# Layer 0 software pipeline deepened: longer lags between the tensor, scalar and vector stages, with the closing x1 steps moved to match

A Trainium2 kernel in raw Bass, reviewed for correctness before it was run.

## The reference

~~~python
import numpy as np
import jax
import jax.numpy as jnp
def _softmax(x, axis=-1):
    return jax.nn.softmax(x, axis=axis)
def _gelu(x):
    return jax.nn.gelu(x, approximate=True)
def _silu(x):
    return jax.nn.silu(x)
def _sigmoid(x):
    return jax.nn.sigmoid(x)
def _layernorm(x, axis=-1, eps=1e-05):
    m = jnp.mean(x, axis=axis, keepdims=True)
    v = jnp.var(x, axis=axis, keepdims=True)
    return (x - m) / jnp.sqrt(v + eps)
def _scatter_add(tgt, idx, src, axis=0):
    return tgt.at[idx].add(src)
def _segment_sum(src, seg, n):
    return jax.ops.segment_sum(src, seg, n)
kernel_name = 'mk_gnn_preln_d2_gnn_r8_8382cb'
def setup_inputs(seed: int=0):
    np.random.seed(seed)
    _w = jnp.asarray
    def _rec_inputs():
        import jax
        import jax.numpy as jnp
        _gk = jax.random.key(seed)
        x = -0.0003713 + 1 * jax.random.normal(jax.random.fold_in(_gk, 1), (12500, 128), jnp.float32)
        _s = jax.random.randint(jax.random.fold_in(_gk, 2), (200000,), 0, 12500, jnp.int32)
        _d = jax.random.randint(jax.random.fold_in(_gk, 3), (200000,), 0, 12500, jnp.int32)
        _loop = jnp.arange(12500, dtype=jnp.int32)
        src = jnp.concatenate([_s, _d, _loop])
        dst = jnp.concatenate([_d, _s, _loop])
        _o = jnp.argsort(dst, stable=True)
        src = src[_o]
        dst = dst[_o]
        edge_attr_64 = -8.16379e-05 + 0.999858 * jax.random.normal(jax.random.fold_in(_gk, 12), (412500, 64), jnp.float32)
        edge_weight = -0.000492943 + 0.999642 * jax.random.normal(jax.random.fold_in(_gk, 14), (412500,), jnp.float32)
        return (x, src, dst, edge_attr_64, edge_weight)
    x, src, dst, edge_attr_64, edge_weight = _rec_inputs()
    def _L0_gnn_setup():
        import jax, jax.numpy as jnp
        import numpy as np
        N_NODES = 12500
        N_EDGES = 200000
        NODE_D = 128
        EDGE_D = 64
        OUT_D = 128
        key = jax.random.key(seed)
        ks = jax.random.split(key, 10)
        node_features = jax.random.normal(ks[0], (N_NODES, NODE_D), dtype=jnp.float32)
        edge_features = jax.random.normal(ks[1], (N_EDGES, EDGE_D), dtype=jnp.float32)
        src = jax.random.randint(ks[2], (N_EDGES,), 0, N_NODES, dtype=jnp.int64 if jax.config.jax_enable_x64 else jnp.int32)
        dst = jax.random.randint(ks[3], (N_EDGES,), 0, N_NODES, dtype=jnp.int64 if jax.config.jax_enable_x64 else jnp.int32)
        def lin(k, out_d, in_d):
            s = 1.0 / np.sqrt(in_d)
            kw, kb = jax.random.split(k)
            w = jax.random.uniform(kw, (out_d, in_d), minval=-s, maxval=s, dtype=jnp.float32)
            b = jax.random.uniform(kb, (out_d,), minval=-s, maxval=s, dtype=jnp.float32)
            return (w, b)
        W_msg_w, W_msg_b = lin(ks[4], OUT_D, NODE_D + EDGE_D)
        W_msg2_w, W_msg2_b = lin(ks[5], OUT_D, OUT_D)
        W_apply_w, W_apply_b = lin(ks[6], OUT_D, OUT_D + NODE_D)
        return {'node_features': node_features, 'edge_features': edge_features, 'src': src, 'dst': dst, 'W_msg_w': W_msg_w, 'W_msg_b': W_msg_b, 'W_msg2_w': W_msg2_w, 'W_msg2_b': W_msg2_b, 'W_apply_w': W_apply_w, 'W_apply_b': W_apply_b}
    _L0_gnn_all = _L0_gnn_setup()
    _L0_gnn_in = {k: v for k, v in _L0_gnn_all.items() if k in ('W_msg_w', 'W_msg_b', 'W_msg2_w', 'W_msg2_b', 'W_apply_w', 'W_apply_b')}
    del _L0_gnn_all
    def _L1_gnn_setup():
        import jax, jax.numpy as jnp
        import numpy as np
        EPS = 1e-09
        LN_EPS = 1e-05
        def _proj_normalize(v):
            return v / (jnp.linalg.norm(v, axis=-1, keepdims=True) + EPS)
        N, E, Fin, Fout = (6250, 75000, 128, 128)
        key = jax.random.key(seed)
        ks = jax.random.split(key, 8)
        x = jax.random.normal(ks[0], (N, Fin), jnp.float32)
        edge_index = jax.random.randint(ks[1], (2, E), 0, N, dtype=jnp.int64)
        edge_weight = jax.random.normal(ks[2], (E,), jnp.float32)
        W_self = jax.random.normal(ks[3], (Fin, Fout), jnp.float32) / np.sqrt(Fin)
        b_self = jnp.zeros((Fout,), jnp.float32)
        W_nb = jax.random.normal(ks[4], (Fin, Fout), jnp.float32) / np.sqrt(Fin)
        b_nb = jnp.zeros((Fout,), jnp.float32)
        gamma = jnp.ones((Fout,), jnp.float32)
        beta = jnp.zeros((Fout,), jnp.float32)
        return dict(x=x, edge_index=edge_index, edge_weight=edge_weight, W_self=W_self, b_self=b_self, W_nb=W_nb, b_nb=b_nb, gamma=gamma, beta=beta)
    _L1_gnn_all = _L1_gnn_setup()
    _L1_gnn_in = {k: v for k, v in _L1_gnn_all.items() if k in ('W_self', 'b_self', 'W_nb', 'b_nb', 'gamma', 'beta')}
    del _L1_gnn_all
    return {'x': x, 'src': src, 'dst': dst, 'edge_attr_64': edge_attr_64, 'edge_weight': edge_weight, 'L0_gnn_W_msg_w': _L0_gnn_in['W_msg_w'], 'L0_gnn_W_msg_b': _L0_gnn_in['W_msg_b'], 'L0_gnn_W_msg2_w': _L0_gnn_in['W_msg2_w'], 'L0_gnn_W_msg2_b': _L0_gnn_in['W_msg2_b'], 'L0_gnn_W_apply_w': _L0_gnn_in['W_apply_w'], 'L0_gnn_W_apply_b': _L0_gnn_in['W_apply_b'], 'L1_gnn_W_self': _L1_gnn_in['W_self'], 'L1_gnn_b_self': _L1_gnn_in['b_self'], 'L1_gnn_W_nb': _L1_gnn_in['W_nb'], 'L1_gnn_b_nb': _L1_gnn_in['b_nb'], 'L1_gnn_gamma': _L1_gnn_in['gamma'], 'L1_gnn_beta': _L1_gnn_in['beta']}
def reference(x, src, dst, edge_attr_64, edge_weight, L0_gnn_W_msg_w, L0_gnn_W_msg_b, L0_gnn_W_msg2_w, L0_gnn_W_msg2_b, L0_gnn_W_apply_w, L0_gnn_W_apply_b, L1_gnn_W_self, L1_gnn_b_self, L1_gnn_W_nb, L1_gnn_b_nb, L1_gnn_gamma, L1_gnn_beta):
    import jax
    import jax.numpy as jnp
    def _L0_gnn_ref(node_features, edge_features, src, dst, W_msg_w, W_msg_b, W_msg2_w, W_msg2_b, W_apply_w, W_apply_b):
        import jax, jax.numpy as jnp
        import numpy as np
        N_NODES = 12500
        N_EDGES = 200000
        NODE_D = 128
        EDGE_D = 64
        OUT_D = 128
        n_nodes = node_features.shape[0]
        x = jnp.concatenate([node_features[src], edge_features], axis=1)
        m = jax.nn.relu(x @ W_msg_w.T + W_msg_b)
        m = jax.nn.relu(m @ W_msg2_w.T + W_msg2_b)
        msum = jax.ops.segment_sum(m, dst, num_segments=n_nodes)
        cnt = jax.ops.segment_sum(jnp.ones((m.shape[0],), m.dtype), dst, num_segments=n_nodes)
        h_neigh = msum / jnp.maximum(cnt, 1.0)[:, None]
        out = jnp.concatenate([node_features, h_neigh], axis=1) @ W_apply_w.T + W_apply_b
        return out
    def _L1_gnn_ref(x, edge_index, edge_weight, W_self, b_self, W_nb, b_nb, gamma, beta):
        import jax, jax.numpy as jnp
        import numpy as np
        EPS = 1e-09
        LN_EPS = 1e-05
        def _proj_normalize(v):
            return v / (jnp.linalg.norm(v, axis=-1, keepdims=True) + EPS)
        N = x.shape[0]
        src, tgt = (edge_index[0], edge_index[1])
        seg_max = jax.ops.segment_max(edge_weight, tgt, num_segments=N)
        ew = jnp.exp(edge_weight - seg_max[tgt])
        denom = jax.ops.segment_sum(ew, tgt, num_segments=N)
        alpha = ew / denom[tgt]
        agg = jax.ops.segment_sum(alpha[:, None] * x[src], tgt, num_segments=N)
        agg = _proj_normalize(agg)
        self_feat = x @ W_self + b_self
        nb_feat = agg @ W_nb + b_nb
        comb = _proj_normalize(0.5 * (self_feat + nb_feat))
        mu = jnp.mean(comb, axis=-1, keepdims=True)
        var = jnp.var(comb, axis=-1, keepdims=True)
        out = (comb - mu) / jnp.sqrt(var + LN_EPS) * gamma + beta
        return out
    edge_index = jnp.stack([src, dst])
    h = jnp.maximum(_layernorm(x, axis=-1), 0.0)
    x = x + _L0_gnn_ref(h, edge_attr_64, src, dst, L0_gnn_W_msg_w, L0_gnn_W_msg_b, L0_gnn_W_msg2_w, L0_gnn_W_msg2_b, L0_gnn_W_apply_w, L0_gnn_W_apply_b)
    h = jnp.maximum(_layernorm(x, axis=-1), 0.0)
    x = x + _L1_gnn_ref(h, edge_index, edge_weight, L1_gnn_W_self, L1_gnn_b_self, L1_gnn_W_nb, L1_gnn_b_nb, L1_gnn_gamma, L1_gnn_beta)
    return x
_drawn_inputs = setup_inputs
def setup_inputs(seed=0):
    import zlib
    import numpy as np
    out = dict(_drawn_inputs(seed))
    spreads = {'L1_gnn_b_self': (0.0, 0.1),
     'L1_gnn_b_nb': (0.0, 0.1),
     'L1_gnn_gamma': (1.0, 0.2),
     'L1_gnn_beta': (0.0, 0.1)}
    factors = {'edge_attr_64': 8.0,
     'L0_gnn_W_msg_w': 4.356,
     'L0_gnn_W_msg_b': 29.882,
     'L0_gnn_W_msg2_b': 5.969,
     'edge_weight': 5.272}
    for name, (base, spread) in spreads.items():
        noise = np.random.default_rng([zlib.crc32(name.encode()), seed]).standard_normal(out[name].shape)
        drawn = base * np.exp(spread * noise) if base else spread * noise
        out[name] = jnp.asarray(drawn.astype(out[name].dtype))
    for name, factor in factors.items():
        out[name] = (out[name] * factor).astype(out[name].dtype)
    return out
~~~

## The kernel before

This version passed the check below.

Parts that the change does not touch are left out, as marked.

~~~python
import concourse.bass as bass
from concourse import mybir
from contextlib import ExitStack
F32 = mybir.dt.float32
BF16 = mybir.dt.bfloat16
I32 = mybir.dt.int32
ALU = mybir.AluOpType
ACT = mybir.ActivationFunctionType
AX = mybir.AxisListType
ds = bass.ds
P = 128
N = 12500
E = 412500
DE = 64
G = 4
T = -(-E // (P * G)) * G
EP = T * P
NG = T // G
NBODY = NG // 8
NPOOL = -(-NG // 8)
NPAIR = -(-NPOOL // 2)
NTF, NREST = divmod(N, P)
NBATCH = -(-(N + P) // (P * G))
NT = NBATCH * G
NP = NT * P
LEN = EP // P
PARTS = 8
FINAL = [min(T, (E - N + (c + 1) * G * P - 1) // P + 1) for c in range(NBATCH)]
X1_AT = -(-FINAL[0] // G) + 3
LAST_BODIES = X1_AT // 8
BIG = 3.4028234e38
LN_EPS = 1e-5
NORM_EPS = 1e-9
FILLS = -(-T // 512)
WS = ["wn", "wa1", "w2", "wa2", "wself", "wnb"]
BS = ["b_msg", "b2", "b_apply", "b_self", "b_nb", "gamma", "beta"]
def gnn(nc, x, edge_t, src_ring, dst_halo, dst_tiles, tile_base, weight_flat, mats, we, rows, out):
    p_table = nc.dram_tensor("p_table", (NP, P), F32, kind="Internal").ap()
    h_table = nc.dram_tensor("h_table", (NP, P), F32, kind="Internal").ap()
    ht_rows = nc.dram_tensor("ht_rows", (NBATCH * P, G * P), F32, kind="Internal").ap()
    self_rows = nc.dram_tensor("self_rows", (NP, P), F32, kind="Internal").ap()
    coef_flat = [nc.dram_tensor(n, (EP,), F32, kind="Internal").ap() for n in ("inv_flat", "alpha_flat")]
    with ExitStack() as ctx:
        def sb(name, shape, dt=F32):
            return ctx.enter_context(nc.sbuf_tensor(name, shape, dt))
        def sem(name):
            return ctx.enter_context(nc.semaphore(name))
        acc = sb("acc", [P, NP])
        xq = sb("xq", [P, NT, P])
        work = sb("work", [P, (10 * G + T // P + 1) * P])
        dloc = sb("dloc", [P, T])
        coef = sb("coef", [P, T])
        base = sb("base", [P, T], I32)
        rows_ring = sb("rows_ring", [P, 8 * G, P])
        idx = sb("idx", [P, 2, 16 * G], I32)
        onehot = sb("onehot", [P, 2, G * P])
        wmat = sb("wmat", [P, len(WS), P])
        we_sb = sb("we_sb", [2 * DE, P])
        brow = sb("brow", [P, len(BS), P])
        ident = sb("ident", [P, P])
        iota = sb("iota", [P, 2 * P])
        ones_b = sb("ones_b", [P, P], BF16)
        bias3 = sb("bias3", [P, 4, P], BF16)
        onec = sb("onec", [P, 1])
        zeroc = sb("zeroc", [P, 1])
        eps = sb("eps", [P, 1])
        unit_eps = sb("unit_eps", [P, 1])
        stat6 = sb("stat6", [P, NT, 6])
# ... lines 69 to 115 left out
        banks = [ctx.enter_context(nc.psum_tensor(f"bank{i}", [P, G * P], F32)) for i in range(8)]
# ... lines 117 to 120 left out
        wide = [onehot[:, :, :].rearrange("p n f -> p (n f)")[:, 0:768], *(work[:, 6144 + 768 * n:6912 + 768 * n] for n in range(3))]
        hot_slots.append([[slot[:, 384 * (j // 2) + 128 * (j % 2):384 * (j // 2) + 128 + 256 * (j % 2)] for j in range(G)] for slot in wide])
        names = """weights_loaded counts_in_loaded soft_in_loaded tile_arrays_loaded pad_zeroed constants_made
            vector_order pool_order pool_turns vector_turns
# ... lines 125 to 127 left out
            scalars_staged scalars_turned coef_filled sums_zeroed0 dloc_ready x_reloaded
            counts_made m1t_in_psum m1t_ready m2_in_psum m2_ready onehot0_ready sums0_in_psum sums0_added
            ht_loaded pre_in_psum pre_added x1_in_psum x1_added var1_ready root1_ready scale1_ready h2_ready sums_zeroed1
            h2_turned h2t_ready self_in_psum self_ready
# ... lines 132 to 134 left out
        S = {n: sem(n) for n in names}
# ... lines 136 to 141 left out
        block = ctx.enter_context(nc.Block())
        def later(c, lag=1):
            return not isinstance(c, int) or c >= lag
        def each(eng, count, body):
            body(0)
            with eng.Fori(1, count) as c:
                body(c)
        def rounds(eng, body, slots, lag=0):
            for c in range(slots):
                body(c, c, 0)
            with eng.Fori(1, NBATCH // slots) as i:
                for h in range(slots):
                    body(slots * i + h, h, i)
            for c in range(NBATCH // slots * slots, NBATCH + lag):
                body(c, c % slots, c // slots)
        def pairs(eng, body, lag=0):
            rounds(eng, body, 2, lag)
        def used(slots, h):
            return (NBATCH - 1 - h) // slots + 1
        def has(c, lag=0):
            return not isinstance(c, int) or 0 <= c - lag < NBATCH
        def before(c, h, i):
            return c - 1, 1 - h, (i if h else i - 1)
        def bodies(eng, body, between=(), beside=None):
            between = dict(between)
            body(0)
            at = 1
            for stop in [*sorted(between), PRE]:
                for i in range(at, stop):
                    body(i)
                at = stop
                if stop in between:
                    between[stop]()
            beside = beside or body
            for i in range(PRE, PRE + NBATCH):
                beside(i)
            for i in range(PRE + NBATCH, NPOOL + 1):
                body(i)
        def closing(i, k, step):
            if isinstance(i, int) and i >= LAST_BODIES:
                step(8 * i + k - X1_AT)
        def live(i, k, lag):
            return not isinstance(i, int) or 0 <= 8 * i + k - lag < NG
        class Order:
            def __init__(self, eng, s):
                self.eng, self.s, self.start, self.n = eng, s, 0, 0
            def mark(self, ins):
                self.n += 1
                ins.then_inc(self.s, 1)
                return self.start + self.n
            def after(self, value):
                self.eng.wait_ge(self.s, value)
            def link(self, ins):
                self.n += 1
                ins.then_inc(self.s, 1)
                self.eng.wait_ge(self.s, self.start + self.n)
            def rounds(self, body, slots):
                start = self.start + self.n
                def counted(c, h, i):
                    self.start, self.n = start + c, 0
                    body(c, h, i)
                    assert self.n == 1
                rounds(self.eng, counted, slots)
                self.start, self.n = start + NBATCH, 0
        CHUNKS1 = [*(range(c, c + 2) for c in range(0, 20, 2)), *(range(c, c + 1) for c in range(20, NBATCH))]
        def columns(arr, chunk):
            return arr[:, chunk[0] * G:(chunk[-1] + 1) * G]
        STRIDE = 4
        at_step = [1 + STRIDE * (n + 1) for n in range(11)]
        PRE = at_step[-1] + 6
        PARTS0 = [range(c, min(c + 3, NBATCH)) for c in range(0, NBATCH, 3)]
        @block.sync
        def _(sp):
            def tiled(table, t0, t1):
                return table[t0 * P:t1 * P, :].rearrange("(t p) f -> p t f", p=P)
            def table_rows(table, c):
                return table[ds(c * (G * P), G * P), :].rearrange("(t p) f -> p t f", p=P)
            def load_x(n):
                t0, t1 = PARTS0[n][0] * G, min((PARTS0[n][-1] + 1) * G, NTF)
# ... lines 221 to 255 left out
            def loads0(i):
                edges0(i, i - PRE if isinstance(i, int) and 0 <= i - PRE < NBATCH else None)
            def load_pre(c):
                if later(c):
                    sp.wait_ge(S["pre_added"], c)
                sp.dma_start(ht_in, ht_rows[ds(c * P, P), :]).then_inc(S["ht_loaded"], 16)
                if not isinstance(c, int) or c < NBATCH - 1:
                    sp.dma_start(xq[:, ds(c * G, G), :], table_rows(x, c)).then_inc(S["x_reloaded"], 16)
                else:
                    sp.dma_start(xq[:, NTF - 1, :], x[(NTF - 1) * P:NTF * P, :]).then_inc(S["x_reloaded"], 16)
                    sp.dma_start(xq[0:NREST, NTF, :], x[NTF * P:N, :]).then_inc(S["x_reloaded"], 16)
            def edges0(i, beside=None):
                for chunk in range(4 * i, min(4 * i + 4, -(-NG // 2))):
                    if chunk >= 4:
                        sp.wait_ge(S["m1t_in_psum"], 2 * chunk - 6)
                    sp.dma_start(ef_ring[chunk % 4], edge_t[chunk, :, :]).then_inc(S2["edges_loaded"][chunk % 4], 16)
                if i >= 2 and i % 2 == 0 and i // 2 + 1 < NPAIR:
                    sp.wait_ge(S["m1t_in_psum"], 8 * i)
                    load_idx(0, i // 2 + 1)
# ... lines 275 to 286 left out
            def reuse_x():
                sp.wait_ge(S["pad_zeroed"], 2)
                stage_scalars(1)
                loads0(PRE)
            for stop, what in ((2, load_soft), (at_step[-1] + 1, lambda: store_scalars(1)), (PRE, reuse_x)):
                for i in range(at, stop):
                    loads0(i)
# ... lines 294 to 303 left out
            def next_idx(i):
                if i >= 2 and i % 2 == 0 and i // 2 + 1 < NPAIR:
                    sp.wait_ge(S["sums1_in_psum"], 8 * i)
                    load_idx(1, i // 2 + 1)
# ... lines 308 to 334 left out
            for c in range(4):
                load_self(c)
            for i in range(NBATCH + 2, NPOOL):
                next_idx(i)
            ahead = 14
# ... lines 340 to 349 left out
        def _(pool):
# ... lines 351 to 362 left out
            def gather(layer, table, i):
# ... lines 364 to 368 left out
                for h in range(2):
                    for k in range(4):
                        if later(i):
                            pool.wait_ge(used, 8 * i + 4 * h + k - 7)
                        if h + k == 0 or later(i):
                            pool.sem_inc(S["pool_turns"], 1)
                        if not live(i, 4 * h + k, 0):
                            break
                        for j in range(G):
# ... lines 378 to 396 left out
        def _(act):
# ... lines 398 to 416 left out
                if 0 <= c - 2 < NBATCH:
                    c2 = c - 2
                    act.wait_ge(S["p_in_psum"], c2 + 1)
                    if c2 >= 2:
                        act.wait_ge(S2["p_stored"][h], 16 * (c2 // 2))
                    act.activation(p_out[h], ps_m1t[h][:, :], ACT.Copy).then_inc(S["p_ready"], 1)
            root0(0)
            for n, part in enumerate(PARTS0):
                if n + 1 < len(PARTS0):
                    root0(n + 1)
                for c in part:
                    table_p(c)
            table_p(NBATCH)
            table_p(NBATCH + 1)
            def fill(n):
                for q in range(FILLS):
                    act.wait_ge(S["scalars_turned"], n * FILLS + q + 1)
                    width = min(512, T - 512 * q)
                    act.activation(coef[:, 512 * q:512 * q + width], ps_m1t[q % 2][:, 0:width], ACT.Copy).then_inc(S["coef_filled"], 1)
            def clear(a, z):
                act.activation(acc[:, a:z], zeroc[:, :].to_broadcast([P, z - a]), ACT.Copy).then_inc(S["sums_zeroed0"], 1)
            act.wait_ge(S["limits0_made"], 1)
            clear(0, LEN + 2)
            act.wait_ge(S["counts_made"], 1)
            clear(LEN + 2, 2 * LEN + 2)
            clear(3 * LEN + 2, NP)
            act.wait_ge(S["dloc_ready"], 1)
            act.wait_ge(S["scalars_stored"], 16)
            clear(2 * LEN + 2, 3 * LEN + 2)
            fill(0)
            def layer0(i):
                for k in range(8):
                    if live(i, k, 0):
                        g, slot = 8 * i + k, k % 2
                        act.wait_ge(S["m1t_in_psum"], g + 1)
                        if later(g, 2):
                            act.wait_ge(S["m2_in_psum"], g - 1)
                        act.activation(m1t_sb[slot], ps_m1t[slot][:, :], ACT.Relu).then_inc(S["m1t_ready"], 1)
                    if live(i, k, 1):
                        g, slot = 8 * i + k - 1, (k + 1) % 2
                        act.wait_ge(S["m2_in_psum"], g + 1)
                        if later(g, 2):
                            act.wait_ge(S["sums0_in_psum"], g - 1)
                        act.activation(m2_sb[slot], ps_m2[slot][:, :], ACT.Relu).then_inc(S["m2_ready"], 1)
                    closing(i, k, x1_step)
            def x1_step(s):
                for n, chunk in enumerate(CHUNKS1):
                    if chunk[-1] == s - 3:
                        act.wait_ge(S["var1_ready"], n + 1)
                        act.activation(columns(sc_a, chunk), columns(var, chunk), ACT.Sqrt, bias=eps[:, :], scale=1.0 / P).then_inc(S["root1_ready"], 1)
                c = s - 6
                if 0 <= c < NBATCH:
                    h, n = c % 2, [c in chunk for chunk in CHUNKS1].index(True)
                    act.wait_ge(S["scale1_ready"], n + 1)
                    if c >= 2:
                        act.wait_ge(S2["h2_stored"][h], 16 * (c // 2))
                    for t in range(G):
                        at = c * G + t
                        ins = act.activation(four(h2_out[h])[:, t, :], xq[:, at, :], ACT.Relu, bias=mean[:, at:at + 1], scale=sc_a[:, at:at + 1])
                    ins.then_inc(S["h2_ready"], 1)
                    act.wait_ge(S["h2_ready"], c + 1)
                    act.dma_start(h_table[c * G * P:(c + 1) * G * P, :].rearrange("(t p) f -> p t f", p=P), four(h2_out[h])).then_inc(S2["h2_stored"][h], 16)
            def exponentials():
                act.wait_ge(S["less_max_ready"], PARTS)
                act.activation(wgt, wgt, ACT.Exp).then_inc(S["exp_ready"], 1)
            bodies(act, layer0, {at_step[4]: exponentials})
            for s in range(8 * (NPOOL + 1) - X1_AT, NBATCH + 6):
                x1_step(s)
            fill(1)
            def self_part(c, h, i):
                act.wait_ge(S["h2_turned"], c + 1)
                if later(c, 2):
                    act.wait_ge(S["self_in_psum"], c - 1)
                act.activation(h2t[h], ps_m1t[h][:, :], ACT.Copy).then_inc(S["h2t_ready"], 1)
                act.wait_ge(S["self_in_psum"], c + 1)
                if later(c, 2):
                    act.wait_ge(S2["self_stored"][h], 16 * i)
                act.activation(self_out[h], ps_m2[h][:, :], ACT.Copy).then_inc(S["self_ready"], 1)
            for c in range(NBATCH):
                self_part(c, c % 2, c // 2)
            def four_of(arr, c):
                return arr[:, c * G:(c + 1) * G]
            order = Order(act, S["scalar_order"])
            def tail_step(s):
                c = s
                if 0 <= c < NBATCH:
                    act.wait_ge(S["sums1_added"], (FINAL[c] + 1) // 2)
                    if c >= 2:
                        act.wait_ge(S["norms_in_psum"], c - 1)
                    act.activation(squares[c % 2], acc[:, c * G * P:(c + 1) * G * P], ACT.Square).then_inc(S["squares_ready"], 1)
                c = s - 1
                if 0 <= c < NBATCH:
                    act.wait_ge(S["norms_in_psum"], c + 1)
                    act.activation(four_of(sc_a, c), four_of(ps_norm, c), ACT.Sqrt).then_inc(S["norm_root_ready"], 1)
                c = s - 5
                if 0 <= c < NBATCH:
                    act.wait_ge(S["unit_arg_ready"], c + 1)
                    order.link(act.activation(four_of(sc_b, c), four_of(sc_b, c), ACT.Sqrt))
                    act.activation(four_of(sc_b, c), four_of(sc_b, c), ACT.Square, bias=unit_eps[:, :]).then_inc(S["unit_root_ready"], 1)
                c = s - 7
                if 0 <= c < NBATCH:
                    act.wait_ge(S["var2_ready"], c + 1)
                    act.activation(four_of(sc_b, c), four_of(sc_b, c), ACT.Sqrt, scale=1.0 / P).then_inc(S["root2_ready"], 1)
                c = s - 9
                if 0 <= c < NBATCH:
# ... lines 522 to 526 left out
            for s in range(NBATCH + 9):
                tail_step(s)
        @block.vector
        def _(dve):
# ... lines 531 to 677 left out
            steps = [limits,
                     lambda: forward(soft_arrays, lim, wgt, ALU.min, ALU.max, -BIG, PARTS),
                     lambda: back_over(soft_arrays, PARTS),
                     less_max,
                     lambda: None,
                     forward_sums,
                     lambda: back_over(soft_arrays, PARTS),
                     lambda: invert(0), lambda: invert(1), lambda: invert(2), lambda: invert(3)]
            def bases(group):
                _, at = nc.values_load_multi_w_load_instructions(
                    base[0:1, ds(G * group, G)], engines=[mybir.EngineType.DVE], min_val=0, max_val=N,
                    skip_runtime_bounds_check_because="destinations are nodes or N")
                return at
            def sums_and_onehots(layer, i, k, lag_sum, lag_hot, in_psum, added, hot):
                slots = (2, 4)[layer]
                adds, hots = live(i, k, lag_sum), live(i, k, lag_hot)
                gs, gh = 8 * i + k - lag_sum, 8 * i + k - lag_hot
                span = 1 + layer
# ... lines 696 to 698 left out
                for j in range(G):
                    if adds and j % span == 0:
                        n = (gs * G + j) // span
                        if n:
                            dve.wait_ge(added, n)
                        win = acc[:, ds(at[j], span * P)]
                        dve.tensor_tensor(win, win, ps_sum[layer][k % slots][:, j * P:(j + span) * P], ALU.add).then_inc(added, 1)
                    if hots:
                        t, width = gh * G + j, P * (1 + layer * (j % 2))
                        ins = dve.tensor_scalar(hot_slots[layer][k % slots][j], iota[:, 0:width], dloc[:, ds(t, 1)], coef[:, ds(t, 1)],
                                                ALU.is_equal, ALU.mult)
                if hots:
                    ins.then_inc(hot, 1)
            def x1_sum(c):
                dve.wait_ge(S["x1_in_psum"], c + 1)
                rows4 = xq[:, c * G:c * G + G, :]
                dve.tensor_tensor(rows4, rows4, four(ps_z[c % 2][:, :]), ALU.add).then_inc(S["x1_added"], 1)
            def x1_scale(n, chunk):
                dve.wait_ge(S["root1_ready"], n + 1)
                shift_and_scale(chunk).then_inc(S["scale1_ready"], 1)
            def x1_step(s):
                s -= 1
                if 0 <= s < NBATCH:
                    x1_sum(s)
                for n, chunk in enumerate(CHUNKS1):
                    if chunk[-1] == s - 3:
                        x1_scale(n, chunk)
                if 0 <= s - 1 < NBATCH:
                    dve.wait_ge(S["x1_added"], s)
                    for t in range(G):
                        at = (s - 1) * G + t
                        ins = dve.bn_stats(stat6[:, at, :], xq[:, at, :])
                    for n, chunk in enumerate(CHUNKS1):
                        if chunk[-1] == s - 1:
                            link(ins)
                            mu, v, me, mo, so = raw_stats(n, chunk)
                            link(dve.tensor_tensor(mu, me, mo, ALU.add))
                            dve.tensor_tensor(v, v, so, ALU.add).then_inc(S["var1_ready"], 1)
            def layer0(i):
                for k in range(8):
                    sums_and_onehots(0, i, k, 2, 0, S["sums0_in_psum"], S["sums0_added"], S["onehot0_ready"])
                    closing(i, k, x1_step)
            def layer0_and_pre(i):
                c = i - PRE
                layer0(i)
                dve.wait_ge(S["pre_in_psum"], c + 1)
                dve.wait_ge(S["x_reloaded"], 16 * c + (32 if isinstance(c, int) and c == NBATCH - 1 else 16))
                dve.tensor_tensor(q_rows(c), q_rows(c), four(ps_z[0][:, :]), ALU.add).then_inc(S["pre_added"], 1)
            dve.wait_ge(S["coef_filled"], FILLS)
            dve.wait_ge(S["sums_zeroed0"], 4)
            inverse_cuts = [0, *range(128, T, 194)]
            inverse = Order(dve, S["inverse_order"])
            def invert_counts(n):
                a, z = inverse_cuts[n], (*inverse_cuts[1:], T)[n]
                inverse.link(dve.reciprocal(coef[:, a:z], coef[:, a:z]))
            between = {n: lambda n=n: invert_counts(n) for n in range(1, len(inverse_cuts))}
            for at, step in [*zip(at_step, steps), (at_step[-1] + 3, clear_last_tiles)]:
                between[at] = (lambda step=step, n=at: (invert_counts(n), step())) if at in between else step
            invert_counts(0)
            bodies(dve, layer0, between, beside=layer0_and_pre)
            def four_of(arr, c):
                return arr[:, c * G:(c + 1) * G]
            marks = {}
            def tail_step(s):
                def batch_at(lag):
                    return s - lag if 0 <= s - lag < NBATCH else None
                inv, raw, arg, scl, gam, fin_c = (batch_at(lag) for lag in (2, 4, 6, 8, 10, 11))
                parts_of = {c: [stat6[:, c * G:(c + 1) * G, j] for j in range(6)] for c in (raw, inv) if c is not None}
                if inv is not None:
                    root = four_of(sc_a, inv)
                    dve.wait_ge(S["norm_root_ready"], inv + 1)
                    marks["inv"] = order.mark(dve.tensor_scalar(root, root, NORM_EPS, None, ALU.add))
                if fin_c is not None:
                    c = fin_c
                    dve.wait_ge(S["scaled_ready"], c + 1)
                    if c >= 4:
                        dve.wait_ge(S2["out_stored"][c % 4], 16 * (c // 4))
                    dve.tensor_tensor(four(fin[c % 4]), four(acc[:, c * G * P:(c + 1) * G * P]), xq[:, c * G:(c + 1) * G, :], ALU.add).then_inc(S["fin_ready"], 1)
                if inv is not None:
                    order.after(marks["inv"])
# ... lines 779 to 792 left out
                    marks["v"] = order.mark(dve.scalar_tensor_tensor(v, diff, P / 4.0, diff, ALU.mult, ALU.mult))
                    marks["r2"] = order.mark(dve.scalar_tensor_tensor(r2, mu, P / 4.0, mu, ALU.mult, ALU.mult))
                if inv is not None:
                    c = inv
                    order.after(marks["inv"])
                    dve.wait_ge(S["nb_in_psum"], c + 1)
                    dve.wait_ge(S2["self_loaded"][c % 4], 16 * (c // 4) + 16)
                    for t in range(G):
                        at = c * G + t
                        ins = dve.scalar_tensor_tensor(acc[:, at * P:(at + 1) * P], ps_nb[c % 3][:, t * P:(t + 1) * P], sc_a[:, at:at + 1],
                                                       four(self_in[c % 4])[:, t, :], ALU.mult, ALU.add)
                    ins.then_inc(S["u_ready"], 1)
                if raw is not None:
                    order.after(marks["r2"])
                    marks["v"] = order.mark(dve.tensor_tensor(v, v, both_parts, ALU.add))
                stats = batch_at(3)
                if stats is not None:
                    dve.wait_ge(S["u_ready"], stats + 1)
                    for at in range(stats * G, stats * G + G):
                        ins = dve.bn_stats(stat6[:, at, :], acc[:, at * P:(at + 1) * P])
                    marks["stats", stats] = order.mark(ins)
                if raw is not None:
                    order.after(marks["v"])
                    dve.tensor_tensor(r2, r2, v, ALU.add).then_inc(S["unit_arg_ready"], 1)
                if scl is not None:
                    scale, mu_s = four_of(sc_b, scl), four_of(mean, scl)
                    dve.wait_ge(S["root2_ready"], scl + 1)
                    marks["scale"] = order.mark(dve.reciprocal(scale, scale))
                if arg is not None:
                    root, v_a = four_of(sc_b, arg), four_of(var, arg)
                    dve.wait_ge(S["unit_root_ready"], arg + 1)
                    dve.scalar_tensor_tensor(root, root, LN_EPS * P, v_a, ALU.mult, ALU.add).then_inc(S["var2_ready"], 1)
                if scl is not None:
                    order.after(marks["scale"])
                    dve.scalar_tensor_tensor(mu_s, mu_s, -0.5, scale, ALU.mult, ALU.mult).then_inc(S["scale2_ready"], 1)
            def layer1(i):
                for k in range(8):
                    sums_and_onehots(1, i, k, 4, 0, S["sums1_in_psum"], S["sums1_added"], S["onehot1_ready"])
                    closing(i, k, lambda s: tail_step(s - 4))
            distance = onehot[:, :, :].rearrange("p n f -> p (n f)")
            for a in range(0, T // 2, 806):
                two = slice(2 * a, 2 * a + 1612)
                link(dve.tensor_tensor(distance[:, 0:806], base[:, two][:, 1::2], base[:, two][:, 0::2], ALU.subtract))
                link(dve.tensor_tensor(dloc[:, two][:, 1::2], dloc[:, two][:, 1::2], distance[:, 0:806], ALU.add))
            dve.wait_ge(S["coef_filled"], 2 * FILLS)
            dve.wait_ge(S["sums_zeroed1"], NBATCH)
            dve.sem_inc(S["vector_turns"], 1)
            def beside1(i):
                layer1(i)
                dve.tensor_tensor(q_rows(i), q_rows(i), over4("beta"), ALU.add)
            for i in range(NBATCH):
                beside1(i)
            for i in range(NBATCH, NPOOL + 1):
                layer1(i)
            for s in range(8 * (NPOOL + 1) - X1_AT - 4, NBATCH + 11):
                tail_step(s)
        @block.tensor
        def _(pe):
            def turn(dst, src):
                for d, s in zip(tiles(dst), src):
                    ins = pe.transpose(d, s, ident[:, :])
                return ins
            def products(dst, pairs_of, bias=None):
                if bias is not None:
                    pe.matmul(four(dst), ones_b[:, :], bias_rows(bias), start=True, stop=False)
                for t in range(G):
                    for n, (left, right) in enumerate(pairs_of):
                        ins = pe.matmul(tiles(dst)[t], left[t], right[t] if isinstance(right, list) else right,
                                        start=bias is None and n == 0,
                                        stop=n == len(pairs_of) - 1 and (bias is None or t == G - 1))
                return ins
            def carry(n, back):
                pe.wait_ge(S["ends_ready"], n)
                pe.matmul(ps_z[0][0:1, 0:P], keep[:, 2:3], ident[:, :], start=True, stop=True)
                pe.matmul(ps_z[0][0:1, P:2 * P], keep[:, back:back + 1], ident[:, :], start=True, stop=True).then_inc(S["ends_turned"], 1)
                pe.wait_ge(S["carry_ready"], n)
                at = (3 if back else 2) * P
# ... lines 870 to 876 left out
                if has(c):
                    pe.wait_ge(S["normed0_ready"], c + 1)
                    pe.wait_ge(S["fourth0_ready"], c + 1)
                    if later(c, 2):
                        pe.wait_ge(S["ht0_ready"], c - 1)
                    turn(ps_z[h][:, :], [normed0[h][:, t, :] for t in range(G)]).then_inc(S["normed0_turned"], 1)
                if has(c, 1):
                    c, h, i = before(c, h, i)
                    pe.wait_ge(S["ht0_ready"], c + 1)
                    if later(c, 2):
                        pe.wait_ge(S["p_ready"], c - 1)
                    products(ps_m1t[h][:, :], [(tiles(ht0[h]), w["wn"])], "b_msg").then_inc(S["p_in_psum"], 1)
            pairs(pe, table_p, lag=1)
            def fill(n):
                pe.wait_ge(S["scalars_staged"], 32 * n + 32)
                for q in range(FILLS):
                    if n * FILLS + q > 1:
                        pe.wait_ge(S["coef_filled"], n * FILLS + q - 1)
                    for j in range(4 * q, min(4 * q + 4, T // P + 1)):
                        h = min(P, T - j * P)
                        ins = pe.transpose(ps_m1t[q % 2][:, (j % 4) * P:(j % 4) * P + h], stage[0:h, j, :], ident[0:h, 0:h])
                    ins.then_inc(S["scalars_turned"], 1)
            carry(1, 0)
            carry(2, 1)
            fill(0)
            pe.wait_ge(S["coef_filled"], FILLS)
            def layer0(i):
                for k in range(8):
                    if live(i, k, 0):
                        g, slot = 8 * i + k, k % 2
                        pe.wait_ge(s_rows[0][k], 64 * i + 64)
                        if later(g, 2):
                            pe.wait_ge(S["m1t_ready"], g - 1)
                        for j in range(G):
                            pe.matmul(tiles(ps_m1t[slot])[j], rows_ring[:, G * k + j, :], ident[:, :], start=j == 0, stop=False, is_transpose=True)
                        chunk, rows_of = k // 2, slice(DE * (k // 4), DE * (k // 4) + DE)
                        pe.wait_ge(S2["edges_loaded"][chunk], 16 * i + 16)
                        pe.matmul(ps_m1t[slot][:, :], we_sb[rows_of, :], ef_ring[chunk][:, slot * 512:slot * 512 + 512], start=False, stop=True).then_inc(S["m1t_in_psum"], 1)
                    if live(i, k, 1):
                        g, slot = 8 * i + k - 1, (k + 1) % 2
                        pe.wait_ge(S["m1t_ready"], g + 1)
                        if later(g, 2):
                            pe.wait_ge(S["m2_ready"], g - 1)
                        products(ps_m2[slot][:, :], [(tiles(m1t_sb[slot]), w["w2"])], "b2").then_inc(S["m2_in_psum"], 1)
                    if live(i, k, 2):
                        g, slot = 8 * i + k - 2, k % 2
                        pe.wait_ge(S["m2_ready"], g + 1)
                        pe.wait_ge(S["onehot0_ready"], g + 1)
                        if later(g, 2):
                            pe.wait_ge(S["sums0_added"], 4 * g - 4)
                        products(ps_agg[slot][:, :], [(tiles(m2_sb[slot]), hot_slots[0][slot])]).then_inc(S["sums0_in_psum"], 1)
                    closing(i, k, x1_product)
            def x1_product(c):
                if 0 <= c < NBATCH:
                    pe.wait_ge(S["sums0_added"], FINAL[c])
                    if c == 0:
                        pe.wait_ge(S["pre_added"], NBATCH)
                    if c >= 2:
                        pe.wait_ge(S["x1_added"], c - 1)
                    products(ps_z[c % 2][:, :], [(tiles(acc[:, c * G * P:(c + 1) * G * P]), w["wa2"])]).then_inc(S["x1_in_psum"], 1)
            def layer0_and_pre(i):
                c = i - PRE
                layer0(i)
                pe.wait_ge(S["ht_loaded"], 16 * c + 16)
                if later(c):
                    pe.wait_ge(S["pre_added"], c)
                products(ps_z[0][:, :], [(tiles(ht_in), w["wa1"])], "b_apply").then_inc(S["pre_in_psum"], 1)
            between = {}
            for n, (step, back) in enumerate(((1, 0), (2, 1), (5, 0), (6, 1))):
                between[at_step[step]] = lambda n=n, back=back: carry(3 + n, back)
            bodies(pe, layer0, between, beside=layer0_and_pre)
            fill(1)
            pe.wait_ge(S["coef_filled"], 2 * FILLS)
            def layer1(i):
                for k in range(8):
                    if live(i, k, 0):
                        g, slot = 8 * i + k, k % 4
                        pe.wait_ge(s_rows[1][k], 64 * i + 64)
                        pe.wait_ge(S["onehot1_ready"], g + 1)
                        if later(g, 4):
                            pe.wait_ge(S["sums1_added"], 2 * g - 6)
                        for j in (1, 0, 3, 2):
                            hot = hot_slots[1][slot][j]
                            first = P * (j // 2 * 2)
                            ins = pe.matmul(ps_sum[1][slot][:, first:first + P * (1 + j % 2)], rows_ring[:, G * k + j, :], hot, start=j % 2 == 1, stop=j % 2 == 0)
                        ins.then_inc(S["sums1_in_psum"], 1)
                    closing(i, k, neighbours)
            def neighbours(c):
                if 0 <= c < NBATCH:
                    pe.wait_ge(S["squares_ready"], c + 1)
                    if c >= 1:
                        pe.wait_ge(S["norm_root_ready"], c)
                    for t in range(G):
                        at = c * G + t
                        ins = pe.matmul(ps_norm[:, at:at + 1], squares[c % 2][:, t * P:(t + 1) * P], onec[:, :], start=True, stop=True)
                    ins.then_inc(S["norms_in_psum"], 1)
                    if c >= 3:
                        pe.wait_ge(S["u_ready"], c - 2)
                    products(ps_nb[c % 3][:, :], [(tiles(acc[:, c * G * P:(c + 1) * G * P]), w["wnb"])]).then_inc(S["nb_in_psum"], 1)
            def beside1(c, h, i):
                pe.wait_ge(S2["h2_loaded"][h], 16 * i + 16)
                if later(c, 2):
                    pe.wait_ge(S["h2t_ready"], c - 1)
                turn(ps_m1t[h][:, :], tiles(h2_in[h])).then_inc(S["h2_turned"], 1)
                layer1(c)
                pe.wait_ge(S["h2t_ready"], c + 1)
                if later(c, 2):
                    pe.wait_ge(S["self_ready"], c - 1)
                products(ps_m2[h][:, :], [(tiles(h2t[h]), w["wself"])], "b_sn").then_inc(S["self_in_psum"], 1)
            for c in range(NBATCH):
                beside1(c, c % 2, c // 2)
            for i in range(NBATCH, NPOOL + 1):
                layer1(i)
_ARGS = ["x", "edge_t", "src_ring", "dst_halo", "dst_tiles", "tile_base", "weight_flat", "mats", "we", "rows"]
def kernel(x, src, dst, edge_attr_64, edge_weight, L0_gnn_W_msg_w, L0_gnn_W_msg_b, L0_gnn_W_msg2_w, L0_gnn_W_msg2_b,
           L0_gnn_W_apply_w, L0_gnn_W_apply_b, L1_gnn_W_self, L1_gnn_b_self, L1_gnn_W_nb, L1_gnn_b_nb, L1_gnn_gamma,
           L1_gnn_beta):
    import numpy as np
    import concourse.bacc as bacc
    from concourse.bass_utils import run_bass_kernel_spmd as run
    c = np.ascontiguousarray
    pad = EP - E
    dst_pad = np.pad(np.asarray(dst), (0, pad), constant_values=N)
    src_pad = np.pad(np.asarray(src), (0, pad))
    ends = np.pad(dst_pad, 1, constant_values=-1)
# ... lines 1002 to 1018 left out
    ins = [nc.dram_tensor(f"in_{n}", arrays[n].shape, mybir.dt.from_np(arrays[n].dtype), kind="ExternalInput").ap() for n in _ARGS]
    out = nc.dram_tensor("rows_out", (N, P), F32, kind="ExternalOutput").ap()
# ... lines 1021 to 1024 left out
~~~

## The change

The layer 0 edge loop overlaps its stages more: the second message product now runs two groups behind the first instead of one, and the aggregation product and window sums run four groups behind instead of two. One-hots are built two groups late, so they keep the same distance from the sums. The closing x1 work of layer 0 gets its own start, `X0_AT = X1_AT + 2`, passed to `closing`, while layer 1 keeps `X1_AT`. The wider spacing should keep the tensor engine from stalling on the ReLU of the group it has just produced.

~~~diff
--- before.py
+++ after.py
@@ -26,8 +26,9 @@
 LEN = EP // P
 PARTS = 8
 FINAL = [min(T, (E - N + (c + 1) * G * P - 1) // P + 1) for c in range(NBATCH)]
 X1_AT = -(-FINAL[0] // G) + 3
+X0_AT = X1_AT + 2
 LAST_BODIES = X1_AT // 8
 BIG = 3.4028234e38
 LN_EPS = 1e-5
 NORM_EPS = 1e-9
@@ -176,11 +177,11 @@
             for i in range(PRE, PRE + NBATCH):
                 beside(i)
             for i in range(PRE + NBATCH, NPOOL + 1):
                 body(i)
-        def closing(i, k, step):
-            if isinstance(i, int) and i >= LAST_BODIES:
-                step(8 * i + k - X1_AT)
+        def closing(i, k, step, at):
+            if i >= LAST_BODIES:
+                step(8 * i + k - at)
         def live(i, k, lag):
             return not isinstance(i, int) or 0 <= 8 * i + k - lag < NG
         class Order:
             def __init__(self, eng, s):
@@ -451,15 +452,15 @@
                         act.wait_ge(S["m1t_in_psum"], g + 1)
                         if later(g, 2):
                             act.wait_ge(S["m2_in_psum"], g - 1)
                         act.activation(m1t_sb[slot], ps_m1t[slot][:, :], ACT.Relu).then_inc(S["m1t_ready"], 1)
-                    if live(i, k, 1):
-                        g, slot = 8 * i + k - 1, (k + 1) % 2
+                    if live(i, k, 2):
+                        g, slot = 8 * i + k - 2, k % 2
                         act.wait_ge(S["m2_in_psum"], g + 1)
                         if later(g, 2):
                             act.wait_ge(S["sums0_in_psum"], g - 1)
                         act.activation(m2_sb[slot], ps_m2[slot][:, :], ACT.Relu).then_inc(S["m2_ready"], 1)
-                    closing(i, k, x1_step)
+                    closing(i, k, x1_step, X0_AT)
             def x1_step(s):
                 for n, chunk in enumerate(CHUNKS1):
                     if chunk[-1] == s - 3:
                         act.wait_ge(S["var1_ready"], n + 1)
@@ -479,9 +480,9 @@
             def exponentials():
                 act.wait_ge(S["less_max_ready"], PARTS)
                 act.activation(wgt, wgt, ACT.Exp).then_inc(S["exp_ready"], 1)
             bodies(act, layer0, {at_step[4]: exponentials})
-            for s in range(8 * (NPOOL + 1) - X1_AT, NBATCH + 6):
+            for s in range(8 * (NPOOL + 1) - X0_AT, NBATCH + 6):
                 x1_step(s)
             fill(1)
             def self_part(c, h, i):
                 act.wait_ge(S["h2_turned"], c + 1)
@@ -735,10 +736,10 @@
                             link(dve.tensor_tensor(mu, me, mo, ALU.add))
                             dve.tensor_tensor(v, v, so, ALU.add).then_inc(S["var1_ready"], 1)
             def layer0(i):
                 for k in range(8):
-                    sums_and_onehots(0, i, k, 2, 0, S["sums0_in_psum"], S["sums0_added"], S["onehot0_ready"])
-                    closing(i, k, x1_step)
+                    sums_and_onehots(0, i, k, 4, 2, S["sums0_in_psum"], S["sums0_added"], S["onehot0_ready"])
+                    closing(i, k, x1_step, X0_AT)
             def layer0_and_pre(i):
                 c = i - PRE
                 layer0(i)
                 dve.wait_ge(S["pre_in_psum"], c + 1)
@@ -827,9 +828,9 @@
                     dve.scalar_tensor_tensor(mu_s, mu_s, -0.5, scale, ALU.mult, ALU.mult).then_inc(S["scale2_ready"], 1)
             def layer1(i):
                 for k in range(8):
                     sums_and_onehots(1, i, k, 4, 0, S["sums1_in_psum"], S["sums1_added"], S["onehot1_ready"])
-                    closing(i, k, lambda s: tail_step(s - 4))
+                    closing(i, k, lambda s: tail_step(s - 4), X1_AT)
             distance = onehot[:, :, :].rearrange("p n f -> p (n f)")
             for a in range(0, T // 2, 806):
                 two = slice(2 * a, 2 * a + 1612)
                 link(dve.tensor_tensor(distance[:, 0:806], base[:, two][:, 1::2], base[:, two][:, 0::2], ALU.subtract))
@@ -911,22 +912,22 @@
                             pe.matmul(tiles(ps_m1t[slot])[j], rows_ring[:, G * k + j, :], ident[:, :], start=j == 0, stop=False, is_transpose=True)
                         chunk, rows_of = k // 2, slice(DE * (k // 4), DE * (k // 4) + DE)
                         pe.wait_ge(S2["edges_loaded"][chunk], 16 * i + 16)
                         pe.matmul(ps_m1t[slot][:, :], we_sb[rows_of, :], ef_ring[chunk][:, slot * 512:slot * 512 + 512], start=False, stop=True).then_inc(S["m1t_in_psum"], 1)
-                    if live(i, k, 1):
-                        g, slot = 8 * i + k - 1, (k + 1) % 2
+                    if live(i, k, 2):
+                        g, slot = 8 * i + k - 2, k % 2
                         pe.wait_ge(S["m1t_ready"], g + 1)
                         if later(g, 2):
                             pe.wait_ge(S["m2_ready"], g - 1)
                         products(ps_m2[slot][:, :], [(tiles(m1t_sb[slot]), w["w2"])], "b2").then_inc(S["m2_in_psum"], 1)
-                    if live(i, k, 2):
-                        g, slot = 8 * i + k - 2, k % 2
+                    if live(i, k, 4):
+                        g, slot = 8 * i + k - 4, k % 2
                         pe.wait_ge(S["m2_ready"], g + 1)
                         pe.wait_ge(S["onehot0_ready"], g + 1)
                         if later(g, 2):
                             pe.wait_ge(S["sums0_added"], 4 * g - 4)
                         products(ps_agg[slot][:, :], [(tiles(m2_sb[slot]), hot_slots[0][slot])]).then_inc(S["sums0_in_psum"], 1)
-                    closing(i, k, x1_product)
+                    closing(i, k, x1_product, X0_AT)
             def x1_product(c):
                 if 0 <= c < NBATCH:
                     pe.wait_ge(S["sums0_added"], FINAL[c])
                     if c == 0:
@@ -959,9 +960,9 @@
                             hot = hot_slots[1][slot][j]
                             first = P * (j // 2 * 2)
                             ins = pe.matmul(ps_sum[1][slot][:, first:first + P * (1 + j % 2)], rows_ring[:, G * k + j, :], hot, start=j % 2 == 1, stop=j % 2 == 0)
                         ins.then_inc(S["sums1_in_psum"], 1)
-                    closing(i, k, neighbours)
+                    closing(i, k, neighbours, X1_AT)
             def neighbours(c):
                 if 0 <= c < NBATCH:
                     pe.wait_ge(S["squares_ready"], c + 1)
                     if c >= 1:
~~~

## The check

The check is the build for the chip, then a run in the instruction-level simulator with its race detector on. The run must end, and the outputs must be finite and agree with the reference within bounds. The ways it can end:

A. it passes
B. a data race: two accesses to the same memory (SBUF, PSUM or DRAM) that nothing orders, a PSUM bank conflict among them
C. a semaphore race: a wait that different increments can meet, or an increment or clear that is not ordered with a wait and can change what the wait sees
D. deadlock or hang: instructions wait on each other for ever, whether the build finds the cycle, the simulator stops, or the run times out
E. NaN or inf turns up in an output or on the way
F. wrong values: finite, but they differ from the reference by more than the check allows
G. a read of memory that was never written or still holds another tile's data, or an access out of bounds
H. the build refuses the kernel: no space, an operand or instruction that the hardware rules do not allow, or a check of the builder such as low-precision accumulation
I. the chip stops the program with an error

## The review, before the run

Constants: T = 3224, NG = 806, NPOOL = 101, NBATCH = 25. `FINAL[0]` = 400511 // 128 + 1 = 3129, so X1_AT = 783 + 3 = 786, X0_AT = 788 and LAST_BODIES = 98. Bodies run i = 0..101, so the position q = 8i + k ends at 815.

**Steady-state buffers, closed**
- `ps_m1t`: the tensor engine writes group q after `m1t_ready >= q-1`, so group q-2 has been read.
- `m1t_sb`: the scalar engine writes group q after `m2_in_psum >= q-1`. That is the product of group q-2, now issued at the same tensor position q.
- `ps_m2`: group q-2 is written after `m2_ready >= q-3`, so group q-4 has been read.
- `m2_sb`: group q-2 is written after `sums0_in_psum >= q-3`. That is the aggregation of group q-4, also at tensor position q, and it needs `m2_ready >= q-3` from scalar position q-2. There is no cycle.
- `ps_agg`: group q-4 waits `sums0_added >= 4*g - 4`, which the vector engine reaches at position q-2.
- `hot_slots[0]`: the lags are now 4 and 2, still two apart. The sum's wait for group q-4 therefore still covers reuse of the slot by group q-2. The wait itself is among lines not shown, but the layer 1 call relies on the same relation.
- All lags are even, so `k % 2` still equals the group's parity. The last lagged group ends at 805 + 4 = 809, inside 815.
- Reciprocals of `coef` are linked before the bodies that use them, and later one-hots only relax this.
- Carry and exponential steps between bodies wait only on positions already issued.

**Transition to layer 1, closed**
- `fill(1)` overwrites `ps_m1t` after the tensor engine waited `m1t_ready >= 806`.
- It overwrites `coef` after `onehot0_ready >= 806`.
- `distance` reuses `onehot` after the vector engine waited for the last `sums0_in_psum`.
- `closing` without `isinstance` is safe, because every caller shown passes a Python integer.

**Closing steps, the doubtful place.** With X0_AT = 788 the largest s reached inside the bodies is 815 - 788 = 27. It was 29 before.
- Tensor: `x1_product(24)` runs at s = 24. Safe.
- Scalar: it needs s up to 30. `for s in range(8 * (NPOOL + 1) - X0_AT, NBATCH + 6)` supplies 28, 29 and 30. Safe by itself.
- Vector: `x1_step` begins with `s -= 1`. `x1_sum(24)` runs at the passed value 25. The statistics and `var1_ready` of batch 24 come at 26.
- Vector scale: it tests `chunk[-1] == s - 3` after the decrement, so the passed value must be `chunk[-1] + 4`. The last chunk is `[24]` and needs 28, which is position 816. No body reaches it.
- The vector engine has no drain loop after `bodies(dve, layer0, between, beside=layer0_and_pre)`. The next code defines `four_of` and the layer 1 steps.
- Under X1_AT the value 28 fell at position 814, so the earlier version needed no drain loop.

`CHUNKS1` has 10 pairs and 5 singles, 15 chunks in all. The vector engine therefore calls `x1_scale` 14 times and `scale1_ready` stops at 14. In its drain loop at s = 30 the scalar engine handles c = 24, chunk n = 14, and waits `scale1_ready >= 15`. No other code shown increments that semaphore.

The scalar engine then never reaches its own `fill(1)`. The tensor engine's `fill(1)` stops at q = 2 on `coef_filled >= 8`. The vector engine stops at `coef_filled` >= 14. `h2_ready` stays at 24, so the last batch of `h_table` is never stored. Nothing can release the chain.

Nothing earlier looks like a race or a bad read, and numerics are unchanged. The least trusted place is the vector engine's `x1_step` under `X0_AT`, which lost two positions and got no drain loop.

Chances: A 3%, B 2%, C 1%, D 91%, E 0.5%, F 1%, G 0.5%, H 0.5%, I 0.5%.

Forecast: D

## The result

The version deadlocked.

~~~text
DeadlockException: Deadlock detected!
simulate(): machine quiescent with 40 timeline(s) still parked — deadlock:
  core 0 I-102024: parked on DeviceAcquire { device: Engine { engine: PE, component: WAIT_STAGE }, role: OTHER, parts: DeviceParts { mask: 65535, mode: 0 } }
  core 0 I-102024: parked on SemWait { wait: SyncWait { sync_type: semaphore, id: 135, ant_name: Some("coef_filled"), wait_mode: sem_ge_imm, wait_value: Some(8), wait_reg: None }, receive_overhead_ns: 29 }
  core 0 I-102025: parked on DeviceAcquire { device: Engine { engine: PE, component: WAIT_STAGE }, role: OTHER, parts: DeviceParts { mask: 65535, mode: 0 } }
  core 0 I-102026: parked on DeviceAcquire { device: Engine { engine: PE, component: WAIT_STAGE }, role: OTHER, parts: DeviceParts { mask: 65535, mode: 0 } }
  core 0 I-102027: parked on DeviceAcquire { device: Engine { engine: PE, component: WAIT_STAGE }, role: OTHER, parts: DeviceParts { mask: 65535, mode: 0 } }
  core 0 I-102029: parked on DeviceAcquire { device: Engine { engine: PE, component: WAIT_STAGE }, role: OTHER, parts: DeviceParts { mask: 65535, mode: 0 } }
  core 0 I-102030: parked on DeviceAcquire { device: Engine { engine: PE, component: WAIT_STAGE }, role: OTHER, parts: DeviceParts { mask: 65535, mode: 0 } }
  core 0 I-102031: parked on DeviceAcquire { device: Engine { engine: PE, component: WAIT_STAGE }, role: OTHER, parts: DeviceParts { mask: 65535, mode: 0 } }
  core 0 I-102032: parked on DeviceAcquire { device: Engine { engine: PE, component: WAIT_STAGE }, role: OTHER, parts: DeviceParts { mask: 65535, mode: 0 } }
  core 0 I-102044: parked on DeviceAcquire { device: Engine { engine: PE, component: WAIT_STAGE }, role: OTHER, parts: DeviceParts { mask: 65535, mode: 0
~~~

## The repair

A later version passed the same check. Against the failing version:

~~~diff
--- before.py
+++ after.py
@@ -751,18 +751,20 @@
             inverse = Order(dve, S["inverse_order"])
             def invert_counts(n):
                 a, z = inverse_cuts[n], (*inverse_cuts[1:], T)[n]
                 inverse.link(dve.reciprocal(coef[:, a:z], coef[:, a:z]))
             between = {n: lambda n=n: invert_counts(n) for n in range(1, len(inverse_cuts))}
             for at, step in [*zip(at_step, steps), (at_step[-1] + 3, clear_last_tiles)]:
                 between[at] = (lambda step=step, n=at: (invert_counts(n), step())) if at in between else step
             invert_counts(0)
             bodies(dve, layer0, between, beside=layer0_and_pre)
+            for s in range(8 * (NPOOL + 1) - X0_AT, NBATCH + 5):
+                x1_step(s)
             def four_of(arr, c):
                 return arr[:, c * G:(c + 1) * G]
             marks = {}
             def tail_step(s):
                 def batch_at(lag):
                     return s - lag if 0 <= s - lag < NBATCH else None
                 inv, raw, arg, scl, gam, fin_c = (batch_at(lag) for lag in (2, 4, 6, 8, 10, 11))
                 parts_of = {c: [stat6[:, c * G:(c + 1) * G, j] for j in range(6)] for c in (raw, inv) if c is not None}
                 if inv is not None:
~~~

## Why

The fault lies in two lines taken together: the added `X0_AT = X1_AT + 2`, and `closing(i, k, x1_step, X0_AT)` in the vector engine's `layer0`. They move the closing steps two positions later, but the vector engine gets no loop for the step pushed past the end.

**The arithmetic.** T = 3224 and NG = 806, so NPOOL = 101. The bodies run i = 0..101, and the last position is 8 · 101 + 7 = 815. `FINAL[0]` = 3129, so X1_AT = 786 and X0_AT = 788. The largest step inside the bodies falls from 815 - 786 = 29 to 815 - 788 = 27.

The vector `x1_step` starts with `s -= 1` and scales a chunk where `chunk[-1] == s - 3`. The passed step must therefore be `chunk[-1] + 4`. `CHUNKS1` has 10 pairs and 5 singles, 15 chunks, and the last is batch 24 alone. It needs step 28. Before the change that was position 814; after it, position 816, which no body reaches. `scale1_ready` therefore gets 14 increments.

**The order of events.**
- Vector, in code order: the bodies, then the `distance` links, then `dve.wait_ge(S["coef_filled"], 2 * FILLS)`, which is 14. No later code shown calls `x1_scale`.
- Scalar, in code order: the bodies, a drain loop over steps 28, 29 and 30, then `fill(1)`. At step 30, c = 24 and n = 14, and it waits `scale1_ready` >= 15.
- Tensor, in code order: the bodies, then `fill(1)`. With FILLS = 7 its waits on `coef_filled` are 6, 7 and then 8 at q = 2. The first `fill` gave exactly 7.

The scalar engine waits for an increment that the vector engine never issues. The tensor and vector engines then wait for the scalar engine's second `fill`.

The message fits: PE is parked on `coef_filled` with `wait_value: Some(8)`. The other printed lines are PE instructions parked on its `WAIT_STAGE`.

**The repair.** It adds one loop after the vector bodies: `for s in range(8 * (NPOOL + 1) - X0_AT, NBATCH + 5): x1_step(s)`. Its bounds are 28 and 30. Step 28 runs `x1_scale` for the last chunk, the fifteenth increment. Step 29 does nothing, because no chunk, sum or statistic matches it. The loop stands before the wait on `coef_filled`, so the scalar engine can pass step 30 and reach its own `fill(1)`.

This cures the fault: it issues missing work, the shift and scale of batch 24, rather than relaxing a wait. A loop over step 28 alone should be enough (not run).

The lag changes in the tensor, scalar and vector `layer0` bodies, and the new signature of `closing`, are kept unchanged in the later version that passed. They are not the fault by themselves. The scalar engine's drain loop was already adjusted to X0_AT. Layer 1 keeps X1_AT and has nothing to do with it.

**Not settled.** The printed message ends before any scalar or vector line. The scalar wait at `scale1_ready` >= 15 comes from the code and from the repair, not from a printed park.

## On a chip

Yes, it would do harm: the missing increment is absent from the program itself, so the scalar engine would wait for ever and the execute would end in a timeout. This rests on the code and on the Trainium skill's "Debugging Trainium Hangs", which lists unsatisfiable semaphore waits as a cause of hangs. No run on a chip is shown.

## The review in hindsight

The review named the fault and the letter. The deciding step was to work out the last step each engine reaches and compare it with the step each one needs: "the passed value must be `chunk[-1] + 4`. The last chunk is `[24]` and needs 28, which is position 816. No body reaches it." Counting `s -= 1` mattered, since without it the last scale would seem to fit at 27.

It then checked that the earlier version reached step 28 at position 814, which explains why a missing drain loop had done no harm until then. It also predicted the tensor engine's stop at `coef_filled >= 8`, which the message prints exactly.

Its statements on where the scalar and vector engines stop are read from the code; the cut message neither shows nor contradicts them. The closed suspicions about the deeper lags agree with the later run, which kept all of them and passed.

## What to carry to other kernels

When a change delays work that runs inside a loop of fixed length, recompute for every engine the last step the loop reaches and the last step that engine's work needs, including any offset inside the step function. Each engine that falls short needs the missing steps issued, by a drain loop of its own or a longer loop, and an engine that needed none before may need one now. Counting the total increments of each semaphore against its highest wait, here 14 against 15, shows the gap before any run.
